# A change to a kernel

A Trainium2 kernel in raw Bass. Each change is traced through the code before it is run; then its result is given, and at the end why.

## The inputs

From the reference program:

~~~python
kernel_name = 'mk_adj_preln_d2_adj_r2_81eb5b'
_drawn_inputs = setup_inputs
def setup_inputs(seed: int=0):
    np.random.seed(seed)
    _w = jnp.asarray
    def _rec_inputs():
        import jax
        import jax.numpy as jnp
        _gk = jax.random.key(seed)
        x = -0.0005207 + 1.001 * jax.random.normal(jax.random.fold_in(_gk, 1), (8192, 128), jnp.float32)
        _w = (1.0 + jnp.arange(8192, dtype=jnp.float32)) ** (-0.5)
        _w = _w / _w.mean()
        _pij = jnp.clip(0.000488281 * _w[:, None] * _w[None, :], 0.0, 1.0)
        _a = jax.random.uniform(jax.random.fold_in(_gk, 2), (8192, 8192)) < _pij
        adj = _a.astype(jnp.int32)
        return (x, adj)
    x, adj = _rec_inputs()
    def _L0_gnn_setup():
        import jax, jax.numpy as jnp
        import numpy as np
        N = 4096
        D_IN = 128
        D_OUT = 128
        NEG_INF = -9000000000000000.0
        key = jax.random.key(seed)
        k1, k2, k3, k4 = jax.random.split(key, 4)
        node_features = jax.random.normal(k1, (N, D_IN), dtype=jnp.float32)
        adjacency_matrix = jax.random.randint(k2, (N, N), 0, 2, dtype=jnp.int32)
        W = jax.random.normal(k3, (D_OUT, D_IN), dtype=jnp.float32) / np.sqrt(D_IN)
        b_W = jnp.zeros((D_OUT,), dtype=jnp.float32)
        a_vec = jax.random.normal(k4, (2 * D_OUT,), dtype=jnp.float32) / np.sqrt(2 * D_OUT)
        b_a = jnp.zeros((1,), dtype=jnp.float32)
        return {'node_features': node_features, 'adjacency_matrix': adjacency_matrix, 'W': W, 'b_W': b_W, 'a_vec': a_vec, 'b_a': b_a}
    _L0_gnn_all = _L0_gnn_setup()
    _L0_gnn_in = {k: v for k, v in _L0_gnn_all.items() if k in ('W', 'b_W', 'a_vec', 'b_a')}
    del _L0_gnn_all
    def _L1_gnn_setup():
        import jax, jax.numpy as jnp
        import numpy as np
        N, F_IN, F_OUT = (4096, 128, 128)
        ALPHA = 0.2
        NEG = -9000000000000000.0
        key = jax.random.key(seed)
        k1, k2, k3, k4, k5 = jax.random.split(key, 5)
        h = jax.random.normal(k1, (N, F_IN), dtype=jnp.float32)
        adj = jax.random.randint(k2, (N, N), 0, 2, dtype=jnp.int32)
        W_w = jax.random.normal(k3, (F_IN, F_OUT), dtype=jnp.float32) / np.sqrt(F_IN)
        W_b = jax.random.normal(k4, (F_OUT,), dtype=jnp.float32) * 0.01
        a = jax.random.normal(k5, (2 * F_OUT, 1), dtype=jnp.float32) / np.sqrt(2 * F_OUT)
        return {'h': h, 'adj': adj, 'W_w': W_w, 'W_b': W_b, 'a': a}
    _L1_gnn_all = _L1_gnn_setup()
    _L1_gnn_in = {k: v for k, v in _L1_gnn_all.items() if k in ('W_w', 'W_b', 'a')}
    del _L1_gnn_all
    return {'x': x, 'adj': adj, 'L0_gnn_W': _L0_gnn_in['W'], 'L0_gnn_b_W': _L0_gnn_in['b_W'], 'L0_gnn_a_vec': _L0_gnn_in['a_vec'], 'L0_gnn_b_a': _L0_gnn_in['b_a'], 'L1_gnn_W_w': _L1_gnn_in['W_w'], 'L1_gnn_W_b': _L1_gnn_in['W_b'], 'L1_gnn_a': _L1_gnn_in['a']}
def setup_inputs(seed=0):
    import zlib
    import numpy as np
    out = dict(_drawn_inputs(seed))
    spreads = {'L0_gnn_b_W': (0.0, 0.1)}
    factors = {'L1_gnn_W_b': 6.954}
    for name, (base, spread) in spreads.items():
        noise = np.random.default_rng([zlib.crc32(name.encode()), seed]).standard_normal(out[name].shape)
        drawn = base * np.exp(spread * noise) if base else spread * noise
        out[name] = jnp.asarray(drawn.astype(out[name].dtype))
    for name, factor in factors.items():
        out[name] = (out[name] * factor).astype(out[name].dtype)
    return out
~~~

## The kernel

This version passes the check below. Parts that the changes do not touch are left out, as marked.

~~~python
import concourse.bass as bass
from concourse import mybir
from contextlib import ExitStack
import math
NODES = 8192
DIM = 128
LAYERS = 2
EPS = 1e-5
TILE = 128
TILES = NODES // TILE
ONE, POS_T, NEG_S = DIM, DIM + 1, DIM + 2
EXT = DIM + 3
TABLE = DIM + 2
# ... lines 14 to 17 left out
PLANES = 8
WORDS = NODES // PLANES
BANK = 512
# ... lines 21 to 26 left out
EDGES_PER_ROW = 4
MARGIN = 4.0
LIST_SLOTS = 4
WEIGHT_SLOTS = 8
EXT_SLOTS = 4
X_SLOTS = 3
X_GROUP = 4
# ... lines 34 to 39 stand in the diff
    def __init__(self, ident, tile, part, parts, cap, groups, chunks, base):
        self.id, self.tile, self.part, self.parts = ident, tile, part, parts
        self.cap, self.groups, self.chunks, self.base = cap, groups, chunks, base
        self.order = None
        self.first = None
def plan_lists():
    lists, base = [], 0
# ... lines 47 to 67 left out
def plan_rounds():
# ... lines 69 to 82 left out
    sums, k, budget = {first_dense + DENSE_STEPS - 1: [Unit(0, [])]}, NODE_ROUNDS + 1, 0
# ... lines 84 to 98 left out
    in_order.insert(3 * DENSE_STEPS + 2, Unit(0, []))
    return order, extract, in_order, sums, k, first_dense
ORDER, EXTRACT, UNITS, SUMS, ROUNDS, FIRST_DENSE = plan_rounds()
TURN_0 = ORDER.index(0)
SUM_ORDER = [[u for k in range(ROUNDS) for u in SUMS.get(k, [])], UNITS]
FIRST_UNIT = [0, len(UNITS)]
U_OF = [{id(u): n for n, u in enumerate(us)} for us in SUM_ORDER]
FINISHED = [[u.tile for u in us] for us in SUM_ORDER]
F_OF = [{t: n for n, t in enumerate(ts)} for ts in FINISHED]
# ... lines 108 to 124 left out
NODES_OF_ROUND = [list(range(TILES * k // NODE_ROUNDS, TILES * (k + 1) // NODE_ROUNDS)) for k in range(NODE_ROUNDS)]
def gat_kernel(nc, x, adj, w_0, b_w_0, a_vec_0, b_a_0, w_1, b_w_1, a_1, out):
# ... lines 127 to 130 left out
    table = [nc.dram_tensor(f"node_table_{l}", (NODES, TABLE), F32, kind="Internal").ap() for l in range(LAYERS)]
    st_dram = [nc.dram_tensor(f"t_and_neg_s_{l}", (2, NODES), F32, kind="Internal").ap() for l in range(LAYERS)]
    x1_dram = nc.dram_tensor("x_after_layer_0", (NODES, DIM), F32, kind="Internal").ap()
    with ExitStack() as ctx:
        def sb(name, shape, dt):
            return ctx.enter_context(nc.sbuf_tensor(name, shape, dt))
        def ps(name, cols=BANK):
            return ctx.enter_context(nc.psum_tensor(name, [128, cols], F32))
        def sem(name):
            return ctx.enter_context(nc.semaphore(name))
        adj_sb = sb("adj_sb", [128, ADJ_SLOTS, HCOLS], I32)
        sign_bytes, gathered_bytes = 2 * NODES, LIST_SLOTS * MAX_CHUNKS * TABLE * 4
        work = sb("work", [128, sign_bytes + gathered_bytes], FP8)
# ... lines 144 to 153 stand in the diff
        slots = sb("slots", [128, 2, 8 * 16], F32)
        slots_b = sb("slots_b", [128, 2, 8 * 16], F32)
        found = sb("found", [128, 2, MAX_CAP], F32)
        found_i = sb("found_i", [128, 2, MAX_CAP], I32)
        word_i = sb("word_i", [128, 2, MAX_CAP], I32)
        bits = sb("bits", [128, 2, MAX_CAP * PLANES], I32)
        column = sb("column", [128, 2, MAX_CAP * PLANES], F32)
# ... lines 161 to 172 left out
        degree = sb("degree", [128, len(LISTS)], F32)
        tile_degree = sb("tile_degree", [128, 2, 1], F32)
        true_degree = sb("true_degree", [128, QUARTERS * TILES], F32)
        overfull = sb("overfull", [128, len(LISTS)], F32)
        z = sb("z", [128, LIST_SLOTS, MAX_CHUNKS], F32)
        leaky = sb("leaky", [128, LIST_SLOTS, MAX_CHUNKS], F32)
        prob = sb("prob", [128, LIST_SLOTS, MAX_CHUNKS], F32)
# ... lines 180 to 186 stand in the diff
        s_left = sb("s_left", [128, 2, TILES], F32)
        s_parts = sb("s_parts", [128, TILES, 3], BF16)
        h_sum = sb("h_sum", [128, DIM], F32)
        mean_row = sb("mean_row", [128, DIM + 1], F32)
        stats = sb("stats", [128, 2, 6], F32)
        mean_var = sb("mean_var", [128, 2, 2], F32)
        var_eps = sb("var_eps", [128, 2, 1], F32)
        rstd = sb("rstd", [128, 2, 1], F32)
        centred = sb("centred", [128, 2, DIM], F32)
        centred_t = sb("centred_t", [128, 2, DIM], F32)
# ... lines 197 to 201 left out
        before = sb("before", [128, 2, 128], F32)
# ... lines 203 to 214 left out
        dense_w = sb("dense_w", [128, 2 * 128 + 2 * EXT], F32)
        b_wide = [dense_w[:, 128 * l:128 * (l + 1)] for l in range(LAYERS)]
        id_and_a = [dense_w[:, 256 + EXT * l:256 + EXT * (l + 1)] for l in range(LAYERS)]
# ... lines 218 to 230 left out
        ps_list = ps("ps_list")
        ps_s = ps("ps_s")
        acc = [ps(f"acc_{p}") for p in range(2)]
        ps_t = ps("ps_t")
        ps_h = ps("ps_h")
        dense_acc = ps_h
        weights_loaded, constants, setup_pe, setup_dve = sem("weights_loaded"), sem("constants"), sem("setup_pe"), sem("setup_dve")
# ... lines 238 to 244 stand in the diff
        tops_done, degree_known, offset_ready, split_ready, member_ready, list_turned, list_ready = \
            sem("tops_done"), sem("degree_known"), sem("offset_ready"), sem("split_ready"), sem("member_ready"), \
            sem("list_turned"), sem("list_ready")
        stats_done, mean_done, centred_done, var_done = sem("stats_done"), sem("mean_done"), sem("centred_done"), sem("var_done")
        rstd_done, turned, copied, projected, ext_done = \
            sem("rstd_done"), sem("turned"), sem("copied"), sem("projected"), sem("ext_done")
        summed_h, st_kept = sem("summed_h"), sem("st_kept")
        table_stored = [sem(f"table_stored_{p}") for p in range(EXT_SLOTS)]
        mean_ready, mean_kept, s_ready = sem("mean_ready"), sem("mean_kept"), sem("s_ready")
        rows_gathered = [sem(f"rows_gathered_{p}") for p in range(LIST_SLOTS)]
        s_spread, z_done, leaky_done, prob_done, lone_done, lone_summed, weighted, chunk_summed = \
# ... lines 256 to 262 stand in the diff
        N_CONST = 25 + PLANES
        x_src = [x, x1_dram]
        x_dst = [x1_dram, out]
        def tiles_of(units):
            return [u.tile for u in units]
        def lists_of(units):
            return [e for u in units for e in u.lists]
        def finish_index(l, t):
            return TILES * l + F_OF[l][t]
        def node_index(l, t):
            return t if l == 0 else TILES + F_OF[0][t]
        def x_of(m):
# ... lines 275 to 286 stand in the diff
            eng.dma_start(x_dst[l][t * TILE:(t + 1) * TILE, :], x_new[:, n % 4, :]).then_inc(x_stored[n % 4], 16)
        def dense_step_of(k):
            return k - FIRST_DENSE if 0 <= k - FIRST_DENSE < DENSE_STEPS else None
        def dense_bank(m):
            return ps_t if m >= TILES else acc[0]
        def store_table(eng, l, t):
            m = node_index(l, t)
            eng.wait_ge(ext_done, m + 1)
            eng.dma_start(table[l][t * TILE:(t + 1) * TILE, :], ext[:, m % EXT_SLOTS, 0:TABLE]).then_inc(table_stored[m % EXT_SLOTS], 16)
        def wait_table(eng, l):
            for p in range(EXT_SLOTS):
                eng.wait_ge(table_stored[p], 16 * TILES // EXT_SLOTS * (l + 1))
# ... lines 299 to 301 left out
        def _(sp):
            sp.dma_start(w_raw[0][:], w_0).then_inc(weights_loaded, 16)
            sp.dma_start(w_raw[1][:], w_1).then_inc(weights_loaded, 16)
            x_tiles = x.rearrange("(t m) d -> m t d", m=TILE)
            for g in range(X_SLOTS):
                sp.dma_start(x_in[:, g, :, :], x_tiles[:, X_GROUP * g:X_GROUP * (g + 1), :]).then_inc(x_loaded[g], 16)
            with nc.allow_non_contiguous_dma(reason="weight vectors onto partitions, once"):
                sp.dma_start(a_raw[0][:], a_vec_0.rearrange("(c p) -> p c", p=DIM)).then_inc(weights_loaded, 16)
                sp.dma_start(a_raw[1][:], a_1.rearrange("(c p) o -> p (c o)", p=DIM)).then_inc(weights_loaded, 16)
                sp.dma_start(b_raw[0][:], b_w_0.rearrange("(p o) -> p o", o=1)).then_inc(weights_loaded, 16)
                sp.dma_start(b_raw[1][:], b_w_1.rearrange("(p o) -> p o", o=1)).then_inc(weights_loaded, 16)
                sp.dma_start(b_a_sb[:], b_a_0.partition_broadcast(128)).then_inc(weights_loaded, 16)
            for k, t in enumerate(ORDER):
                for h in range(HALVES):
                    n = HALVES * k + h
                    if n >= ADJ_SLOTS:
# ... lines 318 to 328 stand in the diff
        @block.gpsimd
        def _(pool):
            pool.memset(minus_half[:], -0.5).then_inc(constants, 1)
            pool.memset(averager[:], 1.0 / NODES).then_inc(constants, 1)
            pool.memset(ident[:], 0.0).then_inc(constants, 1)
            pool.memset(before[:], 1.0).then_inc(constants, 1)
            pool.memset(mean_row[:, DIM:DIM + 1], 1.0).then_inc(constants, 1)
# ... lines 336 to 359 left out
            pool.tensor_scalar(word_part[:], count_h[:, 0:WORDS], 1.0 / WORDS, 1.0, ALU.mult, ALU.mult).then_inc(constants, 1)
            pool.tensor_scalar(ident_h[:, 0, :], ident[:], 1.0, 1.0, ALU.mult, ALU.mult).then_inc(constants, 1)
            pool.wait_ge(constants, 18 + PLANES)
            for b in range(1, PLANES):
                pool.tensor_scalar(ident_h[:, b, :], ident[:], float(1 << b), 1.0, ALU.mult, ALU.mult).then_inc(constants, 1)
# ... lines 365 to 370 left out
            def node_sums(l, t):
                m = node_index(l, t)
                pool.wait_ge(ext_done, m + 1)
                if m % TILES == 0:
# ... lines 375 to 377 left out
                    pool.tensor_copy(h_sum[:], ext[:, m % EXT_SLOTS, 0:DIM]).then_inc(summed_h, 1)
                else:
                    pool.wait_ge(summed_h, m)
                    pool.tensor_tensor(h_sum[:], h_sum[:], ext[:, m % EXT_SLOTS, 0:DIM], ALU.add).then_inc(summed_h, 1)
                pool.tensor_copy(nat_v[:, :, t:t + 1], ext[:, m % EXT_SLOTS, POS_T:NEG_S + 1].rearrange("p (c o) -> p c o", o=1)) \
# ... lines 383 to 392 left out
            for k in range(ROUNDS + 1):
                if k < NODE_ROUNDS:
# ... lines 395 to 398 left out
                if k == NODE_ROUNDS:
                    node_sums(0, TILES - 1)
                    wait_table(pool, 0)
                for e in lists_of(SUMS.get(k + 1, [])):
                    gather(0, e)
                for t in tiles_of(SUMS.get(k - 2, [])):
                    node_sums(1, t)
                for t in tiles_of(SUMS.get(k - 1, [])):
                    power(node_index(1, t))
            for t in tiles_of(SUMS.get(ROUNDS - 1, [])):
# ... lines 409 to 413 left out
        def _(pe):
# ... lines 415 to 420 left out
            for l in range(LAYERS):
                pe.matmul(ps_h[:, 8 * l:8 * l + 3], w_oi[l][:], id_and_a[l][:, DIM:EXT], start=True, stop=True) \
# ... lines 423 to 426 left out
            def pack(k, q):
# ... lines 428 to 438 left out
                for b in range(PLANES // QUARTERS * q, PLANES // QUARTERS * (q + 1)):
                    for h in range(2):
                        first = WORDS * b + BANK * h
                        mm = pe.matmul(packed[:, BANK * h:BANK * (h + 1)], ident_h[:, b, :], sign[:, k % 2, first:first + BANK],
                                       start=False, stop=(b == PLANES - 1), skip_group_check=True)
                mm.then_inc(pack_done, 1)
            def turn_mask(q):
                pe.wait_ge(cast_done, QUARTERS * TURN_0 + q + 1)
                for j in range(MASK_STEPS // QUARTERS * q, MASK_STEPS // QUARTERS * (q + 1)):
# ... lines 448 to 451 left out
                    for c in range(BANK // TILE):
                        first = BANK * j + TILE * c
                        mm = pe.matmul(packed[:, BANK * (j % 2) + TILE * c:BANK * (j % 2) + TILE * (c + 1)],
                                       sign[:, TURN_0 % 2, first:first + TILE], ident_h[:, 0, :], start=True, stop=True,
                                       skip_group_check=True)
                    mm.then_inc(pack_done, 1)
# ... lines 458 to 462 left out
            def spread_s_row(l):
                pe.wait_ge(diag_ready, l + 1)
                if l:
                    pe.wait_ge(x_done, F_OF[0][0] + 1)
                pe.matmul(dense_acc[:, 0:TILE], averager[:], dense_w[:, 0:TILE], start=True, stop=True).then_inc(s_row_spread, 1)
            def dense_sum(l, g):
                n = DENSE_STEPS * l + g
                pe.wait_ge(dense_masked, n + 1)
                if g == 0:
                    pe.wait_ge(s_row_ready, l + 1)
# ... lines 473 to 479 stand in the diff
                pe.wait_ge(degree_known, e.order + 1)
                if e.order:
                    pe.wait_ge(list_ready, e.order)
                pe.matmul(ps_list[:, 0:1], before[:, 0, :], degree[:, e.id:e.id + 1], start=True, stop=True)
                pe.matmul(ps_list[:, 1:2], before[:, 1, :], degree[:, e.id:e.id + 1], start=True, stop=True).then_inc(offset_ready, 1)
            def turn_list(e):
# ... lines 486 to 488 left out
                for c in range(e.chunks):
# ... lines 490 to 492 left out
                    mm = pe.matmul(ps_list[:, width * c:width * (c + 1)], lhs, list_lo[:, p, 0:width], start=False, stop=True,
                                   skip_group_check=True)
                mm.then_inc(list_turned, 1)
            def spread_s(l, units):
# ... lines 497 to 503 left out
                for e in lists:
                    g = G_OF[l][e.id]
                    for c in range(e.chunks):
                        col = MAX_CHUNKS * (g % LIST_SLOTS) + c
                        for part in range(3):
                            mm = pe.matmul(ps_s[:, col:col + 1], member[:, TILE * (e.base + c):TILE * (e.base + c + 1)],
                                           s_parts[:, e.tile, part:part + 1], start=(part == 0), stop=(part == 2), skip_group_check=True)
                    mm.then_inc(s_spread, 1)
            def sum_lone(l, u):
# ... lines 513 to 515 left out
                to = acc[n % 2] if u.lists else dense_acc
                return pe.matmul(to[:, 0:DIM + 1], lone[:, n % 2, :], mean_row[:], start=bool(u.lists), stop=not u.lists, skip_group_check=True)
            def sum_unit(l, u):
# ... lines 519 to 522 left out
                if n >= 2:
                    pe.wait_ge(x_done, n - 1)
# ... lines 525 to 527 left out
                for e in u.lists:
                    g = G_OF[l][e.id]
                    pe.wait_ge(rows_gathered[g % LIST_SLOTS], 16 * GATHERED[l][e.id])
                    for c in range(e.chunks):
                        w = SUMMED[l][e.id] - e.chunks + c
                        pe.wait_ge(weighted, w + 1)
                        pe.matmul(acc[n % 2][:, 0:DIM + 1], weights[:, w % WEIGHT_SLOTS, :], gathered[:, g % LIST_SLOTS, c, 0:DIM + 1],
                                  start=False, stop=(e is u.lists[-1] and c == e.chunks - 1), skip_group_check=True).then_inc(chunk_summed, 1)
            def turn(m):
# ... lines 537 to 543 left out
                pe.transpose(ps_t[:, 0:DIM], centred[:, m % 2, :], ident[:]).then_inc(turned, 1)
# ... lines 545 to 549 left out
            def close_nodes(l):
# ... lines 551 to 553 left out
                pe.matmul(ps_t[:, 0:DIM], averager[:], h_sum[:], start=True, stop=True).then_inc(mean_ready, 1)
            for k in range(ROUNDS + 1):
                units, fresh = SUMS.get(k, []), [node_index(1, t) for t in tiles_of(SUMS.get(k - 1, []))]
                lists = EXTRACT.get(k, [])
                if k < NODE_ROUNDS:
# ... lines 559 to 571 left out
                if k == NODE_ROUNDS:
# ... lines 573 to 589 left out
                spread_s(0, SUMS.get(k + 1, []))
                if dense_step_of(k) is not None:
                    dense_sum(0, dense_step_of(k))
# ... lines 593 to 606 left out
            for i, u in enumerate(UNITS):
                spread_s(1, UNITS[i + 1:i + 2])
                sum_unit(1, u)
                if i % 3 == 2 and i // 3 < DENSE_STEPS:
                    dense_sum(1, i // 3)
        @block.scalar
        def _(act):
# ... lines 614 to 621 left out
            def keep_mask(j):
                act.wait_ge(pack_done, packs(TURN_0 - 1, QUARTERS - 1) + j + 1)
                nc.scalar.activation(mask_t[:, BANK * j:BANK * (j + 1)], packed[:, BANK * (j % 2):BANK * (j % 2 + 1)], ACT.Sign,
                                     saturate=False, accum_out=mask_degree[:, j:j + 1]).then_inc(mask_kept, 1)
            def load_dense(l, g):
                n = DENSE_STEPS * l + g
                if g == 0:
# ... lines 629 to 638 stand in the diff
                width = DENSE_NODES * TILE
                nc.scalar.activation(dense_w[:, 0:width], dense_w[:, 0:width], ACT.Exp).then_inc(dense_exp, 1)
            def keep_s_row(l):
                act.wait_ge(s_row_spread, l + 1)
                nc.scalar.copy(s_row[:], dense_acc[:, 0:TILE]).then_inc(s_row_ready, 1)
            def copy_turned(m):
                act.wait_ge(turned, m + 1)
                if m >= 2:
                    act.wait_ge(projected, m - 1)
                nc.scalar.copy(centred_t[:, m % 2, :], ps_t[:, 0:DIM]).then_inc(copied, 1)
            def load_x(g):
                act.wait_ge(centred_done, X_GROUP * (g - X_SLOTS + 1))
                act.dma_start(x_in[:, g % X_SLOTS, :, :], x.rearrange("(t m) d -> m t d", m=TILE)[:, X_GROUP * g:X_GROUP * (g + 1), :]) \
                   .then_inc(x_loaded[g % X_SLOTS], 16)
# ... lines 653 to 658 left out
            def node_0(m):
                if m == 0:
                    copy_turned(0)
                if m + 1 < TILES:
                    copy_turned(m + 1)
                    if (m + 1) % X_GROUP == X_GROUP - 1 and (m + 1) // X_GROUP + X_SLOTS < X_GROUPS:
                        load_x((m + 1) // X_GROUP + X_SLOTS)
# ... lines 666 to 672 left out
            for k in range(ROUNDS + 1):
                units, fresh = SUMS.get(k, []), tiles_of(SUMS.get(k - 1, []))
                if k < NODE_ROUNDS:
                    ms = NODES_OF_ROUND[k]
                    for q in range(QUARTERS):
                        for m in ms[len(ms) * q // QUARTERS:len(ms) * (q + 1) // QUARTERS]:
                            node_0(m)
                        cast_ahead(k, q)
                    continue
                if k == NODE_ROUNDS:
                    store_table(act, 0, TILES - 1)
                if k == NODE_ROUNDS:
                    keep_s_row(0)
                def cast_or_keep(q):
                    cast_ahead(k, q)
                    if k == TURN_0:
                        for j in range(MASK_STEPS // QUARTERS * q, MASK_STEPS // QUARTERS * (q + 1)):
                            keep_mask(j)
                cast_or_keep(0)
                for e in lists_of(units):
# ... lines 693 to 698 stand in the diff
                cast_or_keep(2)
                for t in fresh[:1]:
# ... lines 701 to 724 stand in the diff
            steps = [0]
            def step(ins):
                steps[0] += 1
                ins.then_inc(dve_steps, 1)
                return steps[0]
            def settle(n=None):
                dve.wait_ge(dve_steps, steps[0] if n is None else n)
            def node_stats(m):
                if m >= TILES:
                    dve.wait_ge(x_done, m - TILES + 1)
                else:
                    dve.wait_ge(x_loaded[(m // X_GROUP) % X_SLOTS], 16 * (m // X_GROUP // X_SLOTS + 1))
# ... lines 737 to 745 left out
            def node_centre(m):
# ... lines 747 to 753 left out
                nc.vector.tensor_scalar(var_eps[:, m % 2, :], mean_var[:, m % 2, 1:2], EPS, None, ALU.add).then_inc(var_done, 1)
            def node_ext(m):
# ... lines 756 to 761 left out
                nc.vector.scalar_tensor_tensor(out=ext[:, m % EXT_SLOTS, :], in0=dense_bank(m)[:, 0:EXT], scalar=rstd[:, m % 2, 0:1],
                                               in1=bias[m // TILES][:], op0=ALU.mult, op1=ALU.add).then_inc(ext_done, 1)
# ... lines 764 to 771 left out
            for l in range(LAYERS):
                ia = id_and_a[l]
                step(nc.vector.tensor_copy(ia[:, 0:DIM], ident[:]))
                step(nc.vector.memset(ia[:, ONE:ONE + 1], 0.0))
                step(nc.vector.tensor_copy(ia[:, POS_T:POS_T + 1], a_raw[l][:, 1:2]))
                step(nc.vector.tensor_scalar(ia[:, NEG_S:NEG_S + 1], a_raw[l][:, 0:1], -1.0, None, ALU.mult))
                step(nc.vector.tensor_scalar(b_wide[l], ident[:], 0.0, b_raw[l][:, 0:1], ALU.mult, ALU.add))
# ... lines 779 to 783 left out
            step(nc.vector.tensor_copy(w_ext[0][:, 0:DIM], w_tr[0][:]))
            step(nc.vector.tensor_copy(w_ext[1][:, 0:DIM], w_raw[1][:]))
            dve.wait_ge(setup_pe, 3 * LAYERS)
            for l in range(LAYERS):
                step(nc.vector.tensor_copy(w_ext[l][:, DIM:EXT], ps_h[:, 8 * l:8 * l + 3]))
                step(nc.vector.tensor_copy(bias[l][:], acc[l][:, 0:EXT]))
            settle()
            for l in range(LAYERS):
                step(nc.vector.tensor_scalar(bias[l][:, ONE:ONE + 1], bias[l][:, ONE:ONE + 1], 1.0, None, ALU.add))
# ... lines 793 to 822 left out
            def read_words(e):
                p = e.order % 2
                settle()
                step(nc.vector.tensor_scalar(found_i[:, p, 0:e.cap], found[:, p, 0:e.cap], float(WORDS), None, ALU.mult))
# ... lines 827 to 832 left out
            def read_bits(e):
                p, shape = e.order % 2, [128, e.cap, PLANES]
                step(nc.vector.tensor_tensor(wide(bits, e), found_i[:, p, 0:e.cap].unsqueeze(2).to_broadcast(shape),
                                             bit_word[:].unsqueeze(1).to_broadcast(shape), ALU.bitwise_and))
            def read_columns(e):
                p, shape = e.order % 2, [128, e.cap, PLANES]
                settle(steps[0] - 1)
                step(nc.vector.tensor_tensor(wide(column, e), word_i[:, p, 0:e.cap].unsqueeze(2).to_broadcast(shape),
                                             plane_col[:].unsqueeze(1).to_broadcast(shape), ALU.add))
            def edge_keys(e):
                p, n = e.order % 2, e.cap * PLANES
                settle()
                step(nc.vector.scalar_tensor_tensor(out=keys[:, p, 0:n], in0=bits[:, p, 0:n], scalar=0.0, in1=column[:, p, 0:n],
                                                    op0=ALU.not_equal, op1=ALU.mult))
# ... lines 847 to 850 left out
            def know_degree(e):
# ... lines 852 to 854 left out
                nc.vector.tensor_reduce(degree[:, e.id:e.id + 1], true_degree[:, QUARTERS * e.tile:QUARTERS * (e.tile + 1)], AX.X, ALU.add) \
                    .then_inc(degree_known, 1)
            def count_edges(e):
# ... lines 858 to 860 left out
                if e.parts > 1:
                    settle()
                    nc.vector.tensor_reduce(degree[:, e.id:e.id + 1], found_in, AX.X, ALU.add).then_inc(degree_known, 1)
# ... lines 864 to 867 left out
            def spread_rows(e):
# ... lines 869 to 879 left out
                nc.vector.scalar_tensor_tensor(out=member[:, TILE * e.base:TILE * e.base + n], in0=count_h[:, 0:n],
                                               scalar=row_list[:, p, 1:2], in1=begun[:, p, 0:n], op0=ALU.is_lt, op1=ALU.mult, saturate=False) \
                    .then_inc(member_ready, 1)
                step(nc.vector.tensor_scalar(overfull[:, e.id:e.id + 1], row_list[:, p, 1:2], float(-n), None, ALU.add))
            def choose_sources(e):
                p, c, width = e.order % 2, e.chunks, SEL_C + e.cap
                lists = ps_list[:, 0:width * c].rearrange("p (c w) -> p c w", w=width)
                shape = [128, c, e.cap]
# ... lines 888 to 893 left out
                step(nc.vector.tensor_tensor(flat, count_s[:, 0:e.cap].unsqueeze(1).to_broadcast(shape),
                                             rank[:, p, 0:c].unsqueeze(2).to_broadcast(shape), ALU.is_equal))
                settle()
                step(nc.vector.tensor_tensor(flat, flat, lists[:, :, SEL_C:width], ALU.mult))
                settle()
                step(nc.vector.tensor_reduce(chosen_sum[:, p, 0:c], flat, AX.X, ALU.add))
                settle()
                nc.vector.tensor_scalar(source[:, e.base:e.base + c], chosen_sum[:, p, 0:c], -1.0, 0.0, ALU.add, ALU.max) \
                    .then_inc(list_ready, 1)
            def add_s_and_t(l, e):
# ... lines 904 to 908 left out
                nc.vector.tensor_tensor(z[:, slot, 0:e.chunks], ps_s[:, MAX_CHUNKS * slot:MAX_CHUNKS * slot + e.chunks],
                                        gathered[:, slot, 0:e.chunks, POS_T:POS_T + 1].rearrange("p c o -> p (c o)"), ALU.add) \
                    .then_inc(z_done, 1)
            def leak(l, e):
# ... lines 913 to 917 left out
                nc.vector.scalar_tensor_tensor(out=leaky[:, slot, 0:e.chunks], in0=z[:, slot, 0:e.chunks], scalar=LEAK,
                                               in1=z[:, slot, 0:e.chunks], op0=ALU.mult, op1=ALU.max).then_inc(leaky_done, 1)
            def mark_lone(l, u):
# ... lines 921 to 927 left out
                if len(ids) > 1:
                    step(nc.vector.tensor_reduce(tile_degree[:, n % 2, :], degree[:, ids[0]:ids[-1] + 1], AX.X, ALU.add))
                    settle()
                    of_tile = tile_degree[:, n % 2, :]
                if n >= 2:
                    dve.wait_ge(x_done, n - 1)
                nc.vector.tensor_scalar(lone[:, n % 2, :], ident[:], of_tile, None, ALU.is_gt).then_inc(lone_done, 1)
            def weigh(l, e):
# ... lines 936 to 939 left out
                for c in range(e.chunks):
# ... lines 941 to 943 left out
                    nc.vector.tensor_scalar(weights[:, w % WEIGHT_SLOTS, :], row_name[:], row_of[:, e.base + c:e.base + c + 1],
                                            prob[:, slot, c:c + 1], ALU.is_equal, ALU.mult).then_inc(weighted, 1)
            def whole(l, u):
                return acc[finish_index(l, u.tile) % 2] if u.lists else dense_acc
            def invert(l, u):
                n = finish_index(l, u.tile)
                if u.lists:
                    dve.wait_ge(chunk_summed, SUMMED[l][u.lists[-1].id])
                else:
                    dve.wait_ge(lone_summed, l + 1)
                nc.vector.reciprocal(rden[:, n % 2, :], whole(l, u)[:, DIM:DIM + 1]).then_inc(rden_done, 1)
# ... lines 955 to 969 stand in the diff
                    dve.wait_ge(s_row_ready, l + 1)
# ... lines 971 to 977 stand in the diff
            def dense_mask(l, g):
                n = DENSE_STEPS * l + g
                width = DENSE_NODES * TILE
                dve.wait_ge(dense_exp, n + 1)
                if n == 0:
                    dve.wait_ge(mask_kept, MASK_STEPS)
                nc.vector.tensor_tensor(dense_w[:, 0:width], dense_w[:, 0:width], mask_t[:, width * g:width * (g + 1)], ALU.mult) \
# ... lines 985 to 988 left out
            def open_layer(l):
                dve.wait_ge(st_kept, TILES * (l + 1))
                t_all, neg_s = nat[:, 0:TILES], nat[:, TILES:2 * TILES]
                if l:
                    dve.wait_ge(s_spread, len(LISTS))
                    dve.wait_ge(dense_summed, DENSE_STEPS)
                nc.vector.tensor_scalar(dense_w[:, 0:TILE], ident[:], nat[:, TILES:TILES + 1], float(-NODES), ALU.mult, ALU.mult) \
                    .then_inc(diag_ready, 1)
                high = step(nc.vector.tensor_scalar(s_parts[:, :, 0], neg_s, -1.0, None, ALU.mult))
                keep_largest(l, 0, w_ext[l][:, 0:DIM])
                dve.wait_ge(dve_steps, high)
                left = step(nc.vector.scalar_tensor_tensor(out=s_left[:, 0, :], in0=neg_s, scalar=-1.0, in1=s_parts[:, :, 0],
                                                           op0=ALU.mult, op1=ALU.subtract))
                keep_largest(l, 1, bias[l][:, 0:DIM])
# ... lines 1003 to 1011 left out
                nc.vector.tensor_copy(mean_row[:, 0:DIM], ps_t[:, 0:DIM]).then_inc(mean_kept, 1)
            def mark_broken():
# ... lines 1014 to 1016 left out
                step(nc.vector.tensor_reduce(degrees[:, 0:1], is_edge[:], AX.X, ALU.add))
                dve.wait_ge(cast_done, QUARTERS * TILES)
                step(nc.vector.tensor_reduce(degrees[:, 1:2], true_degree[:, QUARTERS:QUARTERS * TILES], AX.X, ALU.add))
                step(nc.vector.tensor_reduce(degree_0[:, 1:2], mask_degree[:], AX.X, ALU.add))
# ... lines 1021 to 1054 left out
            for k in range(ROUNDS + 1):
                units, done = SUMS.get(k, []), SUMS.get(k - 1, [])
                lists, fresh = EXTRACT.get(k, []), [node_index(1, t) for t in tiles_of(done)]
                if k < NODE_ROUNDS:
# ... lines 1059 to 1069 left out
                if k == NODE_ROUNDS:
# ... lines 1071 to 1081 left out
                if k == TURN_0 + 1:
                    dve.wait_ge(cast_done, QUARTERS * (TURN_0 + 1))
                    step(nc.vector.tensor_reduce(degree_0[:, 0:1], true_degree[:, 0:QUARTERS], AX.X, ALU.add))
# ... lines 1085 to 1090 left out
                dense_step = dense_step_of(k)
                if dense_step is not None:
# ... lines 1093 to 1111 left out
                if dense_step is not None:
# ... lines 1113 to 1134 left out
            for i, u in enumerate(UNITS):
                scores(u)
                if i % 3 == 2 and i // 3 < DENSE_STEPS:
# ... lines 1138 to 1144 left out
                if i % 3 == 2 and i // 3 < DENSE_STEPS:
# ... lines 1146 to 1149 left out
        h_all = member[:, 0:NODES * 4].bitcast(F32).rearrange("p (t d) -> p t d", d=DIM)
# ... lines 1151 to 1156 left out
        class GeneralSems:
            def __init__(self, l):
                self.x_loaded, self.x_normal, self.scaled = sem(f"gx_loaded_{l}"), sem(f"gx_normal_{l}"), sem(f"gx_scaled_{l}")
                self.node_steps, self.turned, self.copied = sem(f"gnode_steps_{l}"), sem(f"gturned_{l}"), sem(f"gcopied_{l}")
                self.projected, self.node_done = sem(f"gprojected_{l}"), sem(f"gnode_done_{l}")
                self.nat_turned, self.nat_copied = sem(f"gnat_turned_{l}"), sem(f"gnat_copied_{l}")
                self.st_stored, self.t_loaded = sem(f"gst_stored_{l}"), sem(f"gt_loaded_{l}")
                self.rows_loaded, self.row_steps = sem(f"grows_loaded_{l}"), sem(f"grow_steps_{l}")
                self.shifted, self.exp_done = sem(f"gshifted_{l}"), sem(f"gexp_done_{l}")
                self.p_turned, self.p_copied, self.p_used = sem(f"gp_turned_{l}"), sem(f"gp_copied_{l}"), sem(f"gp_used_{l}")
                self.x_done, self.x_stored = sem(f"gx_done_{l}"), sem(f"gx_stored_{l}")
        G = [GeneralSems(l) for l in range(LAYERS)]
        general_block = ctx.enter_context(nc.Block())
        def in_order(eng, counter, base, steps):
            done = [0]
            def step(ins):
# ... lines 1173 to 1175 left out
                eng.wait_ge(counter, base + done[0])
                eng.nop(nofuse=True)
            return step
        @general_block.sync
        def _(sp):
            with sp.If(sp.value_load(use_general[0:1, 0:1]) > 0):
                for l in range(LAYERS):
                    g = G[l]
                    with sp.Fori(0, TILES) as t:
                        sp.dma_start(x_old[:, 0, :], x_src[l][ds(t * TILE, TILE), :]).then_inc(g.x_loaded, 16)
                        sp.wait_ge(g.node_done, t + 1)
                        sp.nop(nofuse=True)
                    sp.wait_ge(g.nat_copied, 1)
                    sp.dma_start(st_dram[l].rearrange("c (t m) -> (c t) m", m=TILE), nat_t[:]).then_inc(g.st_stored, 16)
                    sp.wait_ge(g.st_stored, 16)
                    sp.dma_start(t_wide, st_dram[l][0, :].partition_broadcast(128)).then_inc(g.t_loaded, 16)
                    with sp.Fori(0, TILES) as t:
                        sp.dma_start(adj_rows, adj[ds(t * TILE, TILE), :]).then_inc(g.rows_loaded, 16)
                        sp.dma_start(x_old[:, 0, :], x_src[l][ds(t * TILE, TILE), :]).then_inc(g.rows_loaded, 16)
                        sp.wait_ge(g.x_done, t + 1)
                        sp.nop(nofuse=True)
                        sp.dma_start(x_dst[l][ds(t * TILE, TILE), :], x_new[:, 0, :]).then_inc(g.x_stored, 16)
                        sp.wait_ge(g.x_stored, 16 * t + 16)
                        sp.nop(nofuse=True)
# ... lines 1200 to 1208 left out
        def _(pe):
            with pe.If(pe.value_load(use_general[0:1, 0:1]) > 0):
                for l in range(LAYERS):
                    g = G[l]
                    with pe.Fori(0, TILES) as t:
                        pe.wait_ge(g.x_normal, t + 1)
                        pe.nop(nofuse=True)
                        pe.transpose(ps_t[:, 0:DIM], centred[:, 0, :], ident[:]).then_inc(g.turned, 1)
# ... lines 1217 to 1224 left out
                    with pe.Fori(0, TILES) as t:
                        pe.wait_ge(g.exp_done, t + 1)
                        pe.nop(nofuse=True)
                        for c in range(TILES):
# ... lines 1229 to 1231 left out
                            pe.matmul(acc[0][:, 0:DIM], centred_t[:, 0, :], h_all[:, c, :],
# ... lines 1233 to 1235 left out
                        pe.wait_ge(g.x_done, t + 1)
                        pe.nop(nofuse=True)
        @general_block.scalar
        def _(act):
            with act.If(act.value_load(use_general[0:1, 0:1]) > 0):
                for l in range(LAYERS):
                    g = G[l]
                    with act.Fori(0, TILES) as t:
                        act.wait_ge(g.turned, t + 1)
                        act.nop(nofuse=True)
                        nc.scalar.copy(centred_t[:, 0, :], ps_t[:, 0:DIM]).then_inc(g.copied, 1)
# ... lines 1247 to 1259 left out
        def _(dve):
            node_steps, row_steps = 5, 7
            with dve.If(dve.value_load(use_general[0:1, 0:1]) > 0):
                for l in range(LAYERS):
                    g = G[l]
                    with dve.Fori(0, TILES) as t:
# ... lines 1266 to 1268 left out
                        step(nc.vector.bn_stats(stats[:, 0, :], x_old[:, 0, :]))
                        step(nc.vector.bn_aggr(mean_var[:, 0, :], stats[:, 0, :]))
                        step(nc.vector.tensor_scalar(centred[:, 0, :], x_old[:, 0, :], mean_var[:, 0, 0:1], 0.0,
                                                     ALU.subtract, ALU.max))
                        nc.vector.tensor_scalar(var_eps[:, 0, :], mean_var[:, 0, 1:2], EPS, None, ALU.add).then_inc(g.x_normal, 1)
# ... lines 1274 to 1276 left out
                        step(nc.vector.scalar_tensor_tensor(out=ext[:, 0, :], in0=ps_h[:, 0:EXT], scalar=rstd[:, 0, :],
                                                            in1=bias[l][:], op0=ALU.mult, op1=ALU.add))
                        step(nc.vector.tensor_copy(nat[:].rearrange("p (c t) -> p c t", c=2)[:, :, ds(t, 1)],
                                                   ext[:, 0, POS_T:NEG_S + 1].rearrange("p (c o) -> p c o", o=1)))
                        nc.vector.tensor_copy(h_all[:, ds(t, 1), :].rearrange("p o d -> p (o d)"), ext[:, 0, 0:DIM]) \
# ... lines 1282 to 1287 left out
                    with dve.Fori(0, TILES) as t:
# ... lines 1289 to 1292 left out
                        step(nc.vector.scalar_tensor_tensor(out=score, in0=score, scalar=LEAK, in1=score,
                                                            op0=ALU.mult, op1=ALU.max))
                        step(nc.vector.tensor_scalar(limit, adj_rows, 0.0, 2 * NO_EDGE, ALU.is_gt, ALU.mult))
                        step(nc.vector.scalar_tensor_tensor(out=score, in0=limit, scalar=-NO_EDGE, in1=score,
                                                            op0=ALU.add, op1=ALU.min))
# ... lines 1298 to 1301 left out
                        step(nc.vector.tensor_reduce(row_sum, score, AX.X, ALU.add))
# ... lines 1303 to 1305 left out
                        nc.vector.scalar_tensor_tensor(out=x_new[:, 0, :], in0=acc[0][:, 0:DIM], scalar=row_scale,
                                                       in1=x_old[:, 0, :], op0=ALU.mult, op1=ALU.add).then_inc(g.x_done, 1)
                        dve.wait_ge(g.x_done, t + 1)
                        dve.nop(nofuse=True)
_INS = ['x', 'adj', 'L0_gnn_W', 'L0_gnn_b_W', 'L0_gnn_a_vec', 'L0_gnn_b_a', 'L1_gnn_W_w', 'L1_gnn_W_b', 'L1_gnn_a']
def kernel(**inputs):
# ... lines 1312 to 1317 left out
    for name in _INS:
        a = _np.ascontiguousarray(inputs[name])
        arrays[f"in_{name}_dram"] = a
        args.append(nc.dram_tensor(f"in_{name}_dram", a.shape, _mybir.dt.from_np(a.dtype), kind="ExternalInput").ap())
    args.append(nc.dram_tensor("out_0_dram", (NODES, DIM), _mybir.dt.float32, kind="ExternalOutput").ap())
# ... lines 1323 to 1325 left out
~~~

## The check

Each version is built for the chip and then run in the instruction-level simulator with its race detector on. The run must end, and the outputs must be finite and agree with the reference within bounds. A version can fail by a data race, a semaphore race, a deadlock, NaN or inf, wrong values, a read of memory that it has not written, or a refusal by the build. The simulator fills memory that was never written with NaN and refuses most reads of bytes that still belong to an earlier tile.

## Change 1, to the kernel above

~~~diff
--- before.py
+++ after.py
@@ -34,6 +34,8 @@
 X_GROUPS = TILES // X_GROUP
 NODE_ROUNDS = 7
 DENSE_NODES = 4
+DENSE_SLOTS = 3
+OLD_SLOTS = 6
 DENSE_STEPS = TILES // DENSE_NODES
 MASK_STEPS = 16
 class EdgeList:
@@ -144,10 +146,12 @@
         sign = work[:, 0:sign_bytes].rearrange("p (s c) -> p s c", s=2)
         gathered = work[:, sign_bytes:sign_bytes + gathered_bytes].bitcast(F32).rearrange("p (s c d) -> p s c d", s=LIST_SLOTS, d=TABLE)
         member = sb("member", [128, CHUNKS * TILE], FP8)
-        x_in = sb("x_in", [128, X_SLOTS, X_GROUP, DIM], F32)
+        dense_floats = DENSE_SLOTS * DENSE_NODES * TABLE
+        x_floats = X_SLOTS * X_GROUP * DIM
+        x_and_h = sb("x_and_h", [128, max(dense_floats, x_floats)], F32)
+        x_in = x_and_h[:, 0:x_floats].rearrange("p (s g d) -> p s g d", s=X_SLOTS, g=X_GROUP)
         mask_t = sb("mask_t", [128, NODES], FP8)
-        dense_h = x_in[:].rearrange("p s g d -> p (s g d)")[:, 0:2 * DENSE_NODES * TABLE] \
-            .rearrange("p (s c d) -> p s c d", s=2, c=DENSE_NODES)
+        dense_h = x_and_h[:, 0:dense_floats].rearrange("p (s c d) -> p s c d", s=DENSE_SLOTS, c=DENSE_NODES)
         s_row = sb("s_row", [128, TILE], F32)
         degree_0 = sb("degree_0", [128, 2], F32)
         mask_degree = sb("mask_degree", [128, MASK_STEPS], F32)
@@ -180,7 +184,7 @@
         weights = sb("weights", [128, WEIGHT_SLOTS, TILE], F32)
         lone = sb("lone", [128, 2, TILE], F32)
         rden = sb("rden", [128, 2, 1], F32)
-        x_old = sb("x_old", [128, 4, DIM], F32)
+        x_old = sb("x_old", [128, OLD_SLOTS, DIM], F32)
         x_new = sb("x_new", [128, 4, DIM], F32)
         nat = sb("nat", [128, 2 * TILES], F32)
         nat_t = sb("nat_t", [128, TILE], F32)
@@ -238,7 +242,7 @@
         x_loaded = [sem(f"x_loaded_{g}") for g in range(X_SLOTS)]
         adj_loaded = [sem(f"adj_loaded_{s}") for s in range(ADJ_SLOTS)]
         cast_done, pack_done, mask_kept = sem("cast_done"), sem("pack_done"), sem("mask_kept")
-        dense_loaded = [sem(f"dense_loaded_{p}") for p in range(2)]
+        dense_loaded = [sem(f"dense_loaded_{p}") for p in range(DENSE_SLOTS)]
         diag_ready, s_row_spread, s_row_ready = sem("diag_ready"), sem("s_row_spread"), sem("s_row_ready")
         dense_leaky, dense_exp, dense_masked, dense_summed = \
             sem("dense_leaky"), sem("dense_exp"), sem("dense_masked"), sem("dense_summed")
@@ -256,7 +260,7 @@
             sem("s_spread"), sem("z_done"), sem("leaky_done"), sem("prob_done"), sem("lone_done"), sem("lone_summed"), sem("weighted"), \
             sem("chunk_summed")
         rden_done, x_done = sem("rden_done"), sem("x_done")
-        x_old_loaded = [sem(f"x_old_loaded_{p}") for p in range(4)]
+        x_old_loaded = [sem(f"x_old_loaded_{p}") for p in range(OLD_SLOTS)]
         x_stored = [sem(f"x_stored_{p}") for p in range(4)]
         broken_known, broken_counted, path_known = sem("broken_known"), sem("broken_counted"), sem("path_known")
         dve_steps = sem("dve_steps")
@@ -275,12 +279,12 @@
             return x_in[:, (m // X_GROUP) % X_SLOTS, m % X_GROUP, :] if m < TILES else x_new[:, (m - TILES) % 4, :]
         def load_x_old(eng, l, t):
             n = finish_index(l, t)
-            if n >= 4:
-                eng.wait_ge(x_done, n - 3)
+            if n >= OLD_SLOTS:
+                eng.wait_ge(x_done, n - OLD_SLOTS + 1)
             if l:
                 m = F_OF[0][t]
                 eng.wait_ge(x_stored[m % 4], 16 * (m // 4 + 1))
-            eng.dma_start(x_old[:, n % 4, :], x_src[l][t * TILE:(t + 1) * TILE, :]).then_inc(x_old_loaded[n % 4], 16)
+            eng.dma_start(x_old[:, n % OLD_SLOTS, :], x_src[l][t * TILE:(t + 1) * TILE, :]).then_inc(x_old_loaded[n % OLD_SLOTS], 16)
         def store_x_new(eng, l, t):
             n = finish_index(l, t)
             eng.wait_ge(x_done, n + 1)
@@ -318,11 +322,11 @@
                         sp.wait_ge(cast_done, QUARTERS // HALVES * (n - ADJ_SLOTS + 1))
                     sp.dma_start(adj_sb[:, n % ADJ_SLOTS, :], adj[t * TILE:(t + 1) * TILE, HCOLS * h:HCOLS * (h + 1)]) \
                       .then_inc(adj_loaded[n % ADJ_SLOTS], 16)
-            for t in FINISHED[1][:3]:
+            for t in FINISHED[1][:OLD_SLOTS - 1]:
                 load_x_old(sp, 1, t)
             for i, t in enumerate(FINISHED[1]):
-                if i + 3 < TILES:
-                    load_x_old(sp, 1, FINISHED[1][i + 3])
+                if i + OLD_SLOTS - 1 < TILES:
+                    load_x_old(sp, 1, FINISHED[1][i + OLD_SLOTS - 1])
                 store_x_new(sp, 1, t)
             for p in range(4):
                 sp.wait_ge(x_stored[p], 16 * TILES // 4 * 2)
@@ -473,7 +477,7 @@
                     if l == 0:
                         pe.wait_ge(ext_done, TILES)
                 for c in range(DENSE_NODES):
-                    mm = pe.matmul(dense_acc[:, 0:DIM + 1], dense_w[:, TILE * c:TILE * (c + 1)], dense_h[:, n % 2, c, 0:DIM + 1],
+                    mm = pe.matmul(dense_acc[:, 0:DIM + 1], dense_w[:, TILE * c:TILE * (c + 1)], dense_h[:, n % DENSE_SLOTS, c, 0:DIM + 1],
                                    start=(g == 0 and c == 0), stop=False, skip_group_check=True)
                 mm.then_inc(dense_summed, 1)
             def offsets(e):
@@ -629,10 +633,10 @@
                     wait_table(act, l)
                 if n == 0:
                     act.wait_ge(centred_done, TILES)
-                if n >= 2:
-                    act.wait_ge(dense_summed, n - 1)
+                if n >= DENSE_SLOTS:
+                    act.wait_ge(dense_summed, n - DENSE_SLOTS + 1)
                 rows = table[l].rearrange("(t p) d -> p t d", p=TILE)
-                act.dma_start(dense_h[:, n % 2, :, :], rows[:, DENSE_NODES * g:DENSE_NODES * (g + 1), :]).then_inc(dense_loaded[n % 2], 16)
+                act.dma_start(dense_h[:, n % DENSE_SLOTS, :, :], rows[:, DENSE_NODES * g:DENSE_NODES * (g + 1), :]).then_inc(dense_loaded[n % DENSE_SLOTS], 16)
             def dense_prob(l, g):
                 n = DENSE_STEPS * l + g
                 act.wait_ge(dense_leaky, n + 1)
@@ -693,6 +697,8 @@
                     exp(0, e)
                 if dense_step_of(k) is not None:
                     dense_prob(0, dense_step_of(k))
+                if dense_step_of(k + 2) is not None:
+                    load_dense(0, dense_step_of(k + 2))
                 cast_or_keep(1)
                 for t in fresh:
                     store_x_new(act, 0, t)
@@ -701,24 +707,22 @@
                     copy_turned(node_index(1, t))
                 for t in tiles_of(SUMS.get(k - 2, [])):
                     store_table(act, 1, t)
-                for t in tiles_of(SUMS.get(k + 1, [])):
+                for t in tiles_of(SUMS.get(k + 2, [])):
                     load_x_old(act, 0, t)
                 cast_or_keep(3)
                 for t in fresh[1:]:
                     copy_turned(node_index(1, t))
-                if dense_step_of(k + 1) is not None:
-                    load_dense(0, dense_step_of(k + 1))
             for t in tiles_of(SUMS.get(ROUNDS - 1, [])):
                 store_table(act, 1, t)
             keep_s_row(1)
-            load_dense(1, 0)
-            load_dense(1, 1)
+            for g in range(DENSE_SLOTS):
+                load_dense(1, g)
             for i, u in enumerate(UNITS):
                 for e in u.lists:
                     exp(1, e)
                 if i % 3 == 2 and i // 3 < DENSE_STEPS:
                     dense_prob(1, i // 3)
-                    if i // 3 + 2 < DENSE_STEPS:
+                    if i // 3 >= 1 and i // 3 + 2 < DENSE_STEPS:
                         load_dense(1, i // 3 + 2)
         @block.vector
         def _(dve):
@@ -955,15 +959,15 @@
             def finish(l, u):
                 n = finish_index(l, u.tile)
                 dve.wait_ge(rden_done, n + 1)
-                dve.wait_ge(x_old_loaded[n % 4], 16 * (n // 4 + 1))
+                dve.wait_ge(x_old_loaded[n % OLD_SLOTS], 16 * (n // OLD_SLOTS + 1))
                 if n >= 4:
                     dve.wait_ge(x_stored[n % 4], 16 * (n // 4))
                     dve.wait_ge(centred_done, TILES + min(n - 3, TILES))
                 nc.vector.scalar_tensor_tensor(out=x_new[:, n % 4, :], in0=whole(l, u)[:, 0:DIM], scalar=rden[:, n % 2, :],
-                                               in1=x_old[:, n % 4, :], op0=ALU.mult, op1=ALU.add).then_inc(x_done, 1)
+                                               in1=x_old[:, n % OLD_SLOTS, :], op0=ALU.mult, op1=ALU.add).then_inc(x_done, 1)
             def dense_scores(l, g):
                 n = DENSE_STEPS * l + g
-                dve.wait_ge(dense_loaded[n % 2], 16 * (n // 2 + 1))
+                dve.wait_ge(dense_loaded[n % DENSE_SLOTS], 16 * (n // DENSE_SLOTS + 1))
                 if n:
                     dve.wait_ge(dense_summed, n)
                 if g == 0:
@@ -971,7 +975,7 @@
                 shape = [128, DENSE_NODES, TILE]
                 wide_w = dense_w[:, 0:DENSE_NODES * TILE]
                 step(nc.vector.tensor_tensor(wide_w.rearrange("p (c q) -> p c q", q=TILE), s_row[:].unsqueeze(1).to_broadcast(shape),
-                                             dense_h[:, n % 2, :, POS_T:POS_T + 1].to_broadcast(shape), ALU.add))
+                                             dense_h[:, n % DENSE_SLOTS, :, POS_T:POS_T + 1].to_broadcast(shape), ALU.add))
                 settle()
                 nc.vector.scalar_tensor_tensor(out=wide_w, in0=wide_w, scalar=LEAK, in1=wide_w, op0=ALU.mult, op1=ALU.max) \
                     .then_inc(dense_leaky, 1)
~~~

### Trace

1. Diff, in order.
 - Constants: `DENSE_SLOTS = 3`, `OLD_SLOTS = 6`.
 - SBUF: `x_and_h` backs both `x_in` and a three-slot `dense_h`.
 - `x_old` goes from 4 to 6 slots.
 - `dense_loaded` becomes 3 semaphores, `x_old_loaded` 6.
 - `load_x_old`: slot `n % OLD_SLOTS`, wait `x_done >= n - 5`.
 - SP: layer 1 prefetch distance 5 instead of 3.
 - PE `dense_sum`: slot `n % 3`.
 - ScalarE `load_dense`: slot `n % 3`, wait `dense_summed >= n - 2`.
 - ScalarE round loop: `load_dense` for step k+2, placed after `dense_prob`; the k+1 load at the round's end is removed.
 - ScalarE round loop: `load_x_old` takes `SUMS.get(k + 2)` instead of k+1.
 - ScalarE layer 1: three loads ahead, then step s+2 for s >= 1.
 - VectorE: new slot numbers and waits in `finish` and `dense_scores`.

2. Shapes. TABLE = 130, so `dense_floats` = 3·4·130 = 1560 and `x_floats` = 3·4·128 = 1536. The tensor holds 1560 floats. The rearrangement gives [128,3,4,130] and [128,3,4,128]; both slices fit. The growth is 96 bytes here and 1024 bytes in `x_old`, per partition. The total cannot be formed from the printed lines. All operands stay fp32 SBUF on the same engines as before.

3. Can a dense row load overwrite an `x_in` tile still being read? `load_dense` at n = 0 has `act.wait_ge(centred_done, TILES)`, and steps 1 and 2 follow on ScalarE's own queue, so their DMAs are issued after that wait. The third slot, floats 1040 to 1559, is covered by the same wait. Closed.

4. Dense slot reuse. n = 3 writes slot 0 after `dense_summed >= 1`, meaning step 0 was summed; its sum waited for `dense_masked`, which follows the scores read. n = 15 writes slot 0 after `dense_summed >= 13`, covering step 12. Counts: n = 15 expects 16·(5+1) = 96, and slot 0 has received n = 0, 3, 6, 9, 12, 15. Layer 1 begins at n = 16, slot 1: 16·6 = 96 from n = 1, 4, 7, 10, 13, 16. Two loads of one slot are never in flight together. Closed by the printed wait.

5. Layer 1 dense schedule. The preload issues g = 0, 1, 2. Inside the loop i//3 = 1 loads 3, i//3 = 13 loads 15, and 14 and 15 load nothing. Every step is loaded once. Load g = 3 (n = 19) waits `dense_summed >= 17`, the sum of g = 0, which PE issues at i = 2. No cycle here.

6. Does the earlier position in a layer 0 round block ScalarE? In round k the load is n = k+2-FIRST_DENSE and waits `dense_summed >= k - FIRST_DENSE`. Just before it `dense_prob` waits for `dense_leaky` of step k-FIRST_DENSE, whose scores already waited `dense_summed >= k - FIRST_DENSE`. The new wait is therefore already met. At g = 0, `wait_table(act, 0)` needs all layer 0 stores; the last is issued at k == 7 before any load. This closes, provided that `FIRST_DENSE - 2 >= 7`; the value of FIRST_DENSE is left out.

7. `x_old` slots in steady state. n = 6 waits `x_done >= 1`, meaning finish 0 has read slot 0. n = 58 expects 16·(9+1) = 160 on slot 4, and slot 4 has had 4, 10, ..., 58, ten loads. n = 64 expects 16·11 on slot 4 and waits `x_done >= 59`. On SP, i = 0 loads n = 69 after `x_done >= 64`, then stores n = 64; its own input was among the first five loads. i = 58 loads n = 127, the last one. The layer 1 waits on `x_stored[m % 4]` are unchanged. Numbering agrees on SP, ScalarE and VectorE.

8. With three rounds now covered, does the load in round k wait for a finish that ScalarE itself holds up? With two units per round and b the first index of round k, the last unit of k+2 is b+5 and waits `x_done >= b`. That is the last finish of round k-1, already awaited by `store_x_new` for `fresh`. No cycle there.

9. The first trips of the moved `load_x_old`. For k = 0 to 6 the ScalarE loop runs node work and then `continue`, so the load line is first reached at k = NODE_ROUNDS = 7. Before the change it took `SUMS.get(8)` there, then 9, 10 and so on. After the change k = 7 takes `SUMS.get(9)` and k = 8 takes `SUMS.get(10)`. Which line loads the units of round 8?
 - SP loads only `FINISHED[1]`.
 - The k == NODE_ROUNDS lines on ScalarE are `store_table` and `keep_s_row`; neither loads `x_old`.
 - An unseen line that loaded round 8 would already exist in the earlier version, where it would load those tiles twice beside the k+1 line. The diff adds no such line.
 So nothing loads round 8.

10. Is round 8 populated? A printed line of `plan_rounds` sets `k` to `NODE_ROUNDS + 1` and `budget` to 0, so allocation of sums starts at round 8. The lines that fill it are left out. GPSIMD at k == 7 runs `wait_table(pool, 0)` and then gathers `SUMS.get(8)`, and PE in the same round calls `spread_s(0, SUMS.get(8))`. These fit a nonempty round 8, though an empty one cannot be excluded.

11. Following a nonempty round 8. Its first unit has n = 0 in layer 0. `finish` waits `x_old_loaded[0] >= 16`. The only later load on slot 0 is n = 6, which first waits `x_done >= 1`; `x_done` reaches 1 only when finish 0 completes. With two units in round 8, n = 1 and the n = 7 load are tied the same way. VectorE stops at finish 0. ScalarE stops at round 8's end at the latest, in a wait on `x_done` for either `load_x_old` or the next `store_x_new`. The Trainium skill's hang page names an unsatisfiable set of semaphore waits as a usual cause of a hang. No wrong read precedes it, because VectorE halts before reading `x_old`.

12. The dense load's shift by two has the same opening edge: step 0 is loaded only if FIRST_DENSE >= 9. If FIRST_DENSE is 8, `dense_scores(0, 0)` finds slot 0 never filled; that too would be a stall or a miscounted slot.

13. Weighing. Slot arithmetic, the aliased buffer, the layer 1 prefetch and the steady-state waits close. The shift from k+1 to k+2 has no printed prologue, and round 8, where planning starts, loses its residual rows. If it holds any unit, the stall is certain on every schedule. The forecast is a deadlock at the first finish of layer 0; the remaining doubt is an empty round 8 in the hidden planning lines.

Verdict before the run: it deadlocks (chance of passing: 22 in 100).

### Result

The version deadlocked.

~~~text
DeadlockException: Deadlock detected!
simulate(): machine quiescent with 6 timeline(s) still parked — deadlock:
  Core 0: DVE waits for SP, SP waits for ACT, ACT waits for DVE.
  The program has branches, so an instruction said to be still to come may never run.
  Core 0: DVE is stuck at I-14997 (TensorScalarPtr, kernel.py:966): x_old_loaded_0 (Sem163) is 0 and must be >= 16. SP I-322 (DMACopy, kernel.py:287) would add 16, but comes 108 instructions after I-109, where SP is stuck; 20 more instructions would add to it.
  Core 0: SP is stuck at I-109 (DMACopy, kernel.py:323): cast_done (Sem111) is 42 and must be >= 44. ACT I-11561 (Activation, kernel.py:624) would add 1, but comes 3 instructions after I-11556, where ACT is stuck; 213 more instructions would add to it.
  Core 0: ACT is stuck at I-11556 (DMACopy, kernel.py:291): x_done (Sem162) is 0 and must be >= 1. DVE I-14997 (TensorScalarPtr, kernel.py:966) would add 1, but DVE is stuck at it; 127 more instructions would add to it.
  Core 0: PL is stuck at I-1190 (EventSemaphore, just before kernel.py:374): var_done (Sem134) is 64 and must be >= 65. DVE I-15030 (TensorScalarPtr, kernel.py:758) would add 1, but comes 19 instructions after I-14997, where DVE is stuck; 63 more instructions would add to it.
  Core 0: PE is stuck at I-4408 (EventSemaphore, just before kernel.py:548): centred_done (Sem133) is 64 and must be >= 65. DVE I-15028 (TensorScalarPtr, kernel.py:754) would add 1, but comes 18 instructions after I-14997, where DVE is stuck; 63 more instructions would add to it.
~~~

## Trying a fix

Step 9 found this: no line loads round 8. VectorE waits at `finish` for `x_old_loaded_0` 16, and 21 increments remain of that slot's 22, so exactly n = 0 is missing. ScalarE's wait for `x_done` 1 is `store_x_new`. A one-time prologue suffices; step 12's dense edge needs one too.

~~~diff
--- before.py
+++ after.py
@@ -698,4 +698,6 @@
                 if dense_step_of(k) is not None:
                     dense_prob(0, dense_step_of(k))
+                if k == NODE_ROUNDS and dense_step_of(k + 1) is not None:
+                    load_dense(0, dense_step_of(k + 1))
                 if dense_step_of(k + 2) is not None:
                     load_dense(0, dense_step_of(k + 2))
@@ -708,4 +710,7 @@
                 for t in tiles_of(SUMS.get(k - 2, [])):
                     store_table(act, 1, t)
+                if k == NODE_ROUNDS:
+                    for t in tiles_of(SUMS.get(k + 1, [])):
+                        load_x_old(act, 0, t)
                 for t in tiles_of(SUMS.get(k + 2, [])):
                     load_x_old(act, 0, t)
~~~

Round 7 now loads rounds 8 and 9, in order, so every layer 0 tile is loaded once and the first finish has its rows. The first six loads wait for no `x_done`. The dense prologue acts only if `FIRST_DENSE` is 8, so it cannot load a step twice. No memory or semaphore is added. The remaining risk is a later group of three rounds with more than six units, whose load could wait on its own round; the planning lines are left out. Chance of passing: 86 in 100.

The patched version passed the check.

The patched version passed, which confirms the missing round 8 loads; it was not run on a chip. The patch cures the fault and keeps all six `x_old` slots, the three dense slots and both longer distances. It takes nothing back. The dense prologue acts only where step 0 belongs to round 8, and the failing run rules that out. ScalarE is parked in `store_x_new` in round 9, so it had passed round 8. With `FIRST_DENSE` at 8, `dense_prob(0, 0)` would have held it in round 8, waiting for `dense_leaky`, because no load had filled dense slot 0. The clause above that step 12's dense edge needs a prologue too is therefore wrong: that hunk issues nothing here, and the pass rests on the `x_old` hunk. No other printed place needs mending.

## Why change 1 failed

The rule that decides is in the code: a wait needs an increment that can be issued. Before the change the k + 1 distance gave round 8 its loader at the first trip past `continue`, and that protected the opening units. A chip would be harmed too, since the Trainium skill's page on hangs lists an unsatisfiable set of semaphore waits as a cause of a hang; not run.

The trace in hindsight. The forecast was right, and step 9 decided it. Two clauses of step 11 are false. "The only later load on slot 0 is n = 6" should say the next one: the message counts 21 instructions that would still add to that slot's semaphore. The conclusion stands, since each of them has its own wait on `x_done`. The other is "ScalarE stops at round 8's end at the latest". ScalarE is parked in `store_x_new`, which works on `SUMS.get(k - 1)`, so the round is 9. By step 8's own two units a round, the load at the end of round 8 reaches n = 5 and has no `x_done` wait.

Step 10 rested on left-out planning lines; the stuck `finish` settles that doubt. Steps 6 and 12 left FIRST_DENSE open. The failing run closes both: ScalarE got past round 8, so the value is not 8, and a smaller one would have left step 0 without a load before the change as well. Step 6's proviso holds, and step 12's second fault does not arise.

To carry over. When a prefetch inside a loop is moved further ahead, run the first trip that reaches it and name who now issues the loads that the old distance covered on that trip.
